# A change to a kernel

A Trainium2 kernel in raw Bass. Each change is traced through the code before it is run; then its result is given, and at the end why.

## The inputs

From the reference program:

~~~python
kernel_name = 'mk_gnn_preln_d4_gnn_r64_3d1b52'
~~~

The reference program's inputs, by name, type and shape:

~~~text
x: float32 [100000, 64]
src: int32 [50000]
dst: int32 [50000]
edge_attr_64: float32 [50000, 64]
L0_gnn_W3: float32 [128, 64]
L0_gnn_b3: float32 [128]
L0_gnn_W4: float32 [64, 128]
L0_gnn_b4: float32 [64]
L1_gnn_W: float32 [64, 64]
L1_gnn_b: float32 [64]
L1_gnn_eps: float32 []
L2_gnn_attn_w: float32 [1, 128]
L2_gnn_temp: float32 [9]
~~~

## The kernel

This version passes the check below. Parts that the changes do not touch are left out, as marked.

~~~python
_N, _E, _D = 100000, 50000, 64
def _build(nc, x, src, dst, edge_attr, W3, b3, W4, b4, W1, b1, eps, attn_w, temp, out):
    import math
    from contextlib import ExitStack
    import concourse.bass as bass
    from concourse import mybir
    f32, f16, i32 = mybir.dt.float32, mybir.dt.float16, mybir.dt.int32
    ALU = mybir.AluOpType
    ACT = mybir.ActivationFunctionType
    AXX = mybir.AxisListType.X
    ds = bass.ds
    P = 128
    N, E, D = _N, _E, _D
    HID = W3.shape[0]
    CH = 14
    NCH = 28
    COLS = CH * NCH
    EP = P * COLS
    assert EP >= E and NCH % 2 == 0
# ... lines 20 to 23 left out
    AW = D + 3
    REG = EP + 1
# ... lines 26 to 41 left out
    with ctx:
        def sb(name, shape, dt=f32):
            return ctx.enter_context(nc.sbuf_tensor(name, shape, dt))
        def sem(name):
            return ctx.enter_context(nc.semaphore(name))
        def dram(name, shape, dt=f32):
            return nc.dram_tensor(name, shape, dt, kind="Internal").ap()
        tab_a = dram("tab_a", [N + EP, D])
        tab_b = dram("tab_b", [N + EP, D])
        tab_c = dram("tab_c", [N + EP, D])
        tab_d = dram("tab_d", [N + REG, AW])
        tab_e = dram("tab_e", [N + REG, D])
        alt_d = dram("alt_d", [REG, AW])
        alt_e = dram("alt_e", [REG, D])
        raw = dram("raw", [EP, D])
        attr = dram("attr", [EP, D])
        seatmap = dram("seatmap", [NHI * LOB, 1])
        lookup = dram("lookup", [NHI * LOB, 2])
        flagtab = dram("flagtab", [EP, 1])
        counts = dram("counts", [P, 1])
        widths = dram("widths", [5, P, 1])
        widest = dram("widest", [5, 1])
        X = sb("X", [P, XC, D])
        colS = sb("colS", [P, COLS])
        mx = sb("mx", [P, COLS])
        dst_gat = sb("dst_gat", [P, COLS], i32)
# ... lines 68 to 74 stand in the diff
        pen = sb("pen", [P, COLS])
        ends = sb("ends", [P, COLS])
        goes = sb("goes", [P, COLS])
        front = sb("front", [P, COLS])
        after = sb("after", [P, COLS])
        tend = sb("tend", [P, COLS])
        dinv = sb("dinv", [P, XC])
        dnorm = sb("dnorm", [P, XC])
        snE = sb("snE", [P, COLS])
        s2V = dst_gat.bitcast(f32)
        s2E = eidx.bitcast(f32)
        tmpA = sb("tmpA", [P, COLS])
        tmpB = sb("tmpB", [P, COLS])
        c0 = sb("c0", [P, 1])
        allc = sb("allc", [P, 1])
        noend = sb("noend", [P, 1])
        cc = sb("cc", [P, 1])
        cn = sb("cn", [P, 2])
        base = sb("base", [P, 1])
        wc = sb("wc", [P, 8])
        p512 = sb("p512", [P, 1], i32)
        fr = sb("fr", [P, 8])
        fidx = sb("fidx", [P, 8], i32)
        F_DST, F_SEAT, F_TAB, F_SEAT_W, F_TAB_W, F_OUT, F_TSEAT, F_TTAB = range(8)
        WI = sb("WI", [1, 16], i32)
        WB = sb("WB", [P, 16])
        wcol = sb("wcol", [P, 1])
        offs = sb("offs", [P, 1])
        shortI = sb("shortI", [1, 1], i32)
# ... lines 104 to 124 left out
        G = sb("G", [P, 2, CH, AW])
        idxs = sb("idxs", [P, 2, CH], i32)
# ... lines 127 to 146 left out
        rowsD = sb("rowsD", [P, CH, AW])
        rowsE = sb("rowsE", [P, CH, D])
# ... lines 149 to 154 left out
        FR = sb("FR", [P, 2, AW])
# ... lines 156 to 167 left out
        dst0, next0, prev0, src0 = (early(k).bitcast(i32) for k in range(4))
        cont0, goes0, place0, after0, hm, tm, HT, clsadd, at0 = (early(k) for k in range(4, 13))
        placeI, end0, hi0, lo0 = (early(k).bitcast(i32) for k in range(13, 17))
        found = early(17, 2).rearrange("p (a b) -> p a b", b=2)
        live1, qs, live, depth, flags, got, pos = (early(k) for k in range(19, 26))
        pays, steps_of = [early(26), early(27)], [early(28).bitcast(i32), early(29).bitcast(i32)]
        bit = early(30).bitcast(i32)
        list1, dist1, listI = early(31), early(32).bitcast(i32), early(33).bitcast(i32)
        key, code, keys = early(34).bitcast(i32), early(35), [early(36), early(37)]
# ... lines 177 to 183 left out
        iotaN = flat[:, 53 * COLS:53 * COLS + LOB].bitcast(i32)
# ... lines 185 to 187 left out
        row_be = [rowsB, rowsE]
        row_d = [rowsD, G[:, 0, :, :]]
# ... lines 190 to 200 left out
        dve_step = sem("dve_step")
        pool_step = sem("pool_step")
# ... lines 203 to 228 left out
        gathered = [sem("gathered0"), sem("gathered1")]
        gathered3 = [sem("gathered3_0"), sem("gathered3_1")]
        used = [sem("used0"), sem("used1")]
        raw_ready = sem("raw_ready")
        raw_stored = [sem("raw_stored0"), sem("raw_stored1")]
# ... lines 234 to 259 left out
        f_stored = sem("f_stored")
# ... lines 261 to 265 left out
        class Reached:
            def __init__(self, eng, name, start=0):
                self.eng, self.reg = eng, eng.alloc_register(name)
                eng.reg_mov(self.reg, start)
            def more(self, n):
                self.eng.reg_add(self.reg, self.reg, n)
                return self.reg
            def skip(self, n):
                self.eng.reg_add(self.reg, self.reg, n)
        FIRST = 1
        sp_waited, pool_waited, pe_waited = sem("sp_waited"), sem("pool_waited"), sem("pe_waited")
        def cols(t, c, n=CH):
            return t[:, ds(c * n, n)]
        def seats(table, first, c):
            return table[first:first + EP, :].rearrange("(p j) f -> p j f", p=P)[:, ds(c * CH, CH), :]
        def nodes(table, first):
            return table[ds(first, TILE), :].rearrange("(p j) f -> p j f", p=P)
# ... lines 283 to 293 left out
        def _(sp):
            r_used = [Reached(sp, f"sp_used{s}", FIRST) for s in (0, 1)]
# ... lines 296 to 319 left out
            for t, z in ((tab_d, N + ZERO), (alt_d, ZERO), (tab_e, N + ZERO), (alt_e, ZERO)):
                sp.dma_start(t[z:z + 1, :], zrow[:, 0:t.shape[1]]).then_inc(zeros_stored, 16)
            def load_tiles(first, last):
                with sp.Fori(first, last) as i:
                    for s in (0, 1):
                        sp.wait_ge(x_free[s], r_xf[s].reg)
                        sp.sem_inc(sp_waited, 1)
                        r_xf[s].skip(1)
# ... lines 328 to 336 left out
            for s in (0, 1):
                sp.wait_ge(x_free[s], r_xf[s].reg)
                sp.sem_inc(sp_waited, 1)
                r_xf[s].skip(1)
                sp.dma_start(xin[:, s, :, :], nodes(x, TILES[NT - 2 + s])).then_inc(x_loaded[s], 16)
            for s in (0, 1):
                sp.wait_ge(x_free[s], r_xf[s].reg)
# ... lines 344 to 355 left out
            r_fs = Reached(sp, "sp_fs")
            r_st = {k: Reached(sp, f"sp_stored_{k}", FIRST) for k in "abc"}
            for k, t in (("a", tab_a), ("b", tab_b), ("c", tab_c)):
                if k == "c":
                    sp.wait_ge(attr_stored[0], 16 * NCH)
                    sp.wait_ge(attr_stored[1], 16 * NCH)
                sp.wait_ge(stored[k], r_st[k].more(16 * NCH))
                sp.sem_inc(sp_waited, 1)
                sp.wait_ge(f_stored, r_fs.more(16))
                sp.sem_inc(sp_waited, 1)
                with sp.Fori(0, NCH // 2) as i:
                    for s in (0, 1):
                        c = 2 * i + s
                        sp.wait_ge(used[s], r_used[s].reg)
                        sp.sem_inc(sp_waited, 1)
                        r_used[s].skip(1)
# ... lines 372 to 375 left out
        def _(pool):
            r_step = Reached(pool, "pool_steps")
            r_used = [Reached(pool, f"pool_used{s}", FIRST) for s in (0, 1)]
            r_raw = [Reached(pool, f"pool_raw{s}", FIRST) for s in (0, 1)]
# ... lines 380 to 384 left out
            r_fs = Reached(pool, "pool_fs")
# ... lines 386 to 389 left out
            def last_row(table):
                pool.reg_add(bound, zero, table.shape[0] - 1)
            def gather(to, table, index, s):
                pool.indirect_dma_start(to, None, table, bass.IndirectOffsetOnAxis(ap=index, axis=0),
                                        bounds_check=bound, oob_is_err=False).then_inc(s, 16)
            def scatter(table, index, frm, s):
                pool.indirect_dma_start(table, bass.IndirectOffsetOnAxis(ap=index, axis=0), frm, None,
                                        bounds_check=bound, oob_is_err=False).then_inc(s, 16)
            pool.iota(placeI[:, :], pattern=[[1, COLS]], base=0, channel_multiplier=COLS).then_inc(pool_step, 1)
            pool.wait_ge(pool_step, r_step.more(1))
            pool.sem_inc(pool_waited, 1)
            pool.iota(p512[:, :], pattern=[[1, 1]], base=0, channel_multiplier=512).then_inc(pool_step, 1)
            pool.wait_ge(pool_step, r_step.more(1))
            pool.sem_inc(pool_waited, 1)
            pool.iota(iotaN, pattern=[[1, LOB]], base=0, channel_multiplier=LOB).then_inc(pool_step, 1)
            pool.wait_ge(pool_step, r_step.more(1))
            pool.sem_inc(pool_waited, 1)
            pool.iota(iota16[:, :], pattern=[[1, LOB]], base=0, channel_multiplier=0,
                      allow_small_or_imprecise_dtypes=True).then_inc(pool_step, 1)
            pool.wait_ge(pool_step, r_step.more(1))
            pool.sem_inc(pool_waited, 1)
            pool.memset(ident[:, :], 0.0).then_inc(pool_step, 1)
            pool.wait_ge(pool_step, r_step.more(1))
            pool.sem_inc(pool_waited, 1)
            pool.affine_select(out=ident[:, :], in_=ident[:, :], compare_op=ALU.not_equal, fill=1.0,
                               base=0, pattern=[[-1, P]], channel_multiplier=1).then_inc(pool_step, 1)
            pool.wait_ge(pool_step, r_step.more(1))
# ... lines 417 to 420 left out
            last_row(seatmap)
            with pool.Fori(0, NCH // 2) as i:
                for s in (0, 1):
                    pool.tensor_copy(idxs[:, s, :], cols(end0, 2 * i + s))
                    pool.tensor_copy(vals[:, s, :], cols(place0, 2 * i + s)).then_inc(pool_step, 1)
                    pool.wait_ge(pool_step, r_step.more(1))
                    pool.sem_inc(pool_waited, 1)
                    last_row(seatmap)
                    for j in range(CH):
                        scatter(seatmap, idxs[:, s, j:j + 1], vals[:, s, j:j + 1], seated[s])
# ... lines 431 to 434 left out
            last_row(lookup)
            with pool.Fori(0, NCH // 2) as i:
                for s in (0, 1):
                    pool.tensor_copy(idxs[:, s, :], cols(src0, 2 * i + s)).then_inc(pool_step, 1)
                    pool.wait_ge(pool_step, r_step.more(1))
                    pool.sem_inc(pool_waited, 1)
                    last_row(lookup)
                    for j in range(CH):
                        gather(pair[:, s, j, :], lookup, idxs[:, s, j:j + 1], found_some[s])
                for s in (0, 1):
                    pool.wait_ge(found_some[s], r_fs2[s].more(16 * CH))
                    pool.sem_inc(pool_waited, 1)
                    pool.tensor_copy(found[:, ds((2 * i + s) * CH, CH), :], pair[:, s, :, :]).then_inc(pool_step, 1)
                    pool.wait_ge(pool_step, r_step.more(1))
# ... lines 449 to 454 left out
            with pool.Fori(0, LEVELS + 1):
# ... lines 456 to 466 left out
                last_row(flagtab)
                short_cols = pool.value_load(shortI[0:1, 0:1], min_val=0, max_val=COLS)
                with pool.Fori(0, NCH // 2) as i:
                    with pool.If(i * (2 * CH) < short_cols):
                        for s in (0, 1):
                            pool.tensor_copy(idxs[:, s, :], cols(listI, 2 * i + s)).then_inc(pool_step, 1)
                            pool.wait_ge(pool_step, r_step.more(1))
                            pool.sem_inc(pool_waited, 1)
                            last_row(flagtab)
                            for j in range(CH):
                                gather(look[:, s, j:j + 1], flagtab, idxs[:, s, j:j + 1], looked[s])
                        for s in (0, 1):
                            pool.wait_ge(looked[s], r_lk[s].more(16 * CH))
                            pool.sem_inc(pool_waited, 1)
                            pool.tensor_copy(cols(got, 2 * i + s), look[:, s, :]).then_inc(pool_step, 1)
                            pool.wait_ge(pool_step, r_step.more(1))
# ... lines 483 to 485 left out
            last_row(x)
            for j in range(COLS):
                gather(X[:, j, :], x, dst_gat[:, j:j + 1], x_gathered)
                if j % (2 * CH) == 2 * CH - 1:
                    pool.wait_ge(x_gathered, 16 * (j + 1))
            gather(X[:, FC, :], x, fidx[:, F_DST:F_DST + 1], x_gathered)
            r_ag = [Reached(pool, f"pool_ag{h}") for h in (0, 1)]
            r_as = [Reached(pool, f"pool_as{h}") for h in (0, 1)]
            half = CH // 2
            def attr_rows(c, first):
                pool.tensor_copy(idxs[:, 0, :], cols(eidx, c)).then_inc(pool_step, 1)
                pool.wait_ge(pool_step, r_step.more(1))
                pool.sem_inc(pool_waited, 1)
                last_row(edge_attr)
                for h in (0, 1):
                    if not first:
                        pool.wait_ge(attr_stored[h], r_as[h].more(16))
                        pool.sem_inc(pool_waited, 1)
                    for j in range(h * half, h * half + half):
                        gather(G[:, 1, j, 0:D], edge_attr, idxs[:, 0, j:j + 1], attr_gathered[h])
                for h in (0, 1):
                    pool.wait_ge(attr_gathered[h], r_ag[h].more(16 * half))
                    pool.sem_inc(pool_waited, 1)
                    pool.dma_start(attr.rearrange("(p j) f -> p j f", p=P)[:, ds(c * CH + h * half, half), :],
                                   G[:, 1, h * half:h * half + half, 0:D]).then_inc(attr_stored[h], 16)
            attr_rows(0, True)
            with pool.Fori(1, NCH) as c:
# ... lines 513 to 550 stand in the diff
                    pool.sem_inc(pool_waited, 1)
# ... lines 552 to 562 stand in the diff
            front_rows(tab_a, F_TAB_W, fown[:, 0, :])
            pool.wait_ge(stored["a"], r_stored["a"].more(16 * NCH))
            pool.sem_inc(pool_waited, 1)
            pool.wait_ge(dense_stored["a"][0], FIRST + 16 * NT // 2)
            pool.wait_ge(dense_stored["a"][1], FIRST + 16 * NT // 2)
            pool.sem_inc(pool_waited, 1)
            pool.wait_ge(dense_stored["d"][0], FIRST + 16 * NT // 2)
            pool.wait_ge(dense_stored["d"][1], FIRST + 16 * NT // 2)
            pool.sem_inc(pool_waited, 1)
            sweep(tab_a, idxA, D)
            front_sums(raw, F_SEAT, F_TSEAT, D)
            front_rows(tab_b, F_TAB_W, rowsB[:, 0, :])
            pool.wait_ge(stored["b"], r_stored["b"].more(16 * NCH))
            pool.sem_inc(pool_waited, 1)
            pool.wait_ge(dense_stored["b"][0], FIRST + 16 * NT // 2)
            pool.wait_ge(dense_stored["b"][1], FIRST + 16 * NT // 2)
            pool.sem_inc(pool_waited, 1)
            sweep(tab_b, idxA, D)
            front_sums(raw, F_SEAT, F_TSEAT, D)
            front_rows(tab_c, F_TAB_W, rowsC[:, 0, :])
            pool.wait_ge(stored["c"], r_stored["c"].more(16 * NCH))
            pool.sem_inc(pool_waited, 1)
            pool.wait_ge(dense_stored["c"][0], FIRST + 16 * NT // 2)
            pool.wait_ge(dense_stored["c"][1], FIRST + 16 * NT // 2)
# ... lines 587 to 593 stand in the diff
            pool.wait_ge(step_done, r_sd.more(1))
            pool.sem_inc(pool_waited, 1)
            with pool.Fori(0, K2 // 2) as n:
                for table, to, k, at, last, put in ((tab_d, alt_d, 2 * n + 1, F_SEAT, F_TSEAT, F_SEAT_W),
# ... lines 598 to 607 stand in the diff
            pool.wait_ge(dense_stored["e"][1], FIRST + 16 * NT // 2)
            pool.sem_inc(pool_waited, 1)
            with pool.Fori(0, K3 // 2) as n:
                for table, to, k, at, last, put in ((tab_e, alt_e, 2 * n + 1, F_SEAT, F_TSEAT, F_SEAT_W),
# ... lines 612 to 620 stand in the diff
                scatter(out, dst_out[:, j:j + 1], X[:, j, :], final_stored)
            scatter(out, fidx[:, F_OUT:F_OUT + 1], X[:, FC, :], final_stored)
            pool.wait_ge(final_stored, 16 * (COLS + 1))
        @block.scalar
        def _(act):
            r_var = Reached(act, "act_var")
            r_rows = Reached(act, "act_rows")
            r_raw = Reached(act, "act_raw")
            r_rt = Reached(act, "act_rt")
            r_hid = Reached(act, "act_hid")
            r_dif = Reached(act, "act_dif")
            def root(R):
                act.wait_ge(var_ready, r_var.more(1))
                nc.scalar.activation(lnw[:, 4, 0:R], lnw[:, 3, 0:R], ACT.Sqrt, bias=lneps[:, 0:1],
                                     scale=1.0 / D).then_inc(sd_ready, 1)
            def turn_copy(R, T=TR):
                q = R // 2
                for a, b in ((0, min(q, 4)), (4, q)):
                    if b > a:
                        act.wait_ge(rowsT_ready, r_rt.more(1))
                        last = nc.scalar.activation(hT[:, a:b, :].rearrange("p a b -> p (a b)"),
# ... lines 642 to 656 left out
            def store_rows(to, frm, s):
                act.wait_ge(rows_ready, r_rows.more(1))
                act.dma_start(to, frm).then_inc(s, 16)
            def store_raw(to, s, W):
                act.wait_ge(raw_ready, r_raw.more(1))
                act.dma_start(to, G[:, s, :, 0:W]).then_inc(raw_stored[s], 16)
# ... lines 663 to 665 left out
            for s in (0, 1):
                act.sem_inc(raw_stored[s], FIRST)
# ... lines 668 to 675 left out
            def conv_rows(s):
                act.wait_ge(dense_stored["e"][s], r_be[s].reg)
                r_be[s].skip(16)
# ... lines 679 to 684 left out
            def store_d(s, first):
                store_rows(nodes(tab_d, first), row_d[s][:, :, :], dense_stored["d"][s])
# ... lines 687 to 689 left out
            def store_e(s, first):
                act.wait_ge(rows_ready, r_rows.more(1))
                act.dma_start(nodes(out, first), xout[:, s, :, :]).then_inc(out_stored[s], 16)
                act.dma_start(nodes(tab_e, first), row_be[s][:, :, :]).then_inc(dense_stored["e"][s], 16)
# ... lines 694 to 696 left out
            def dense_half(s, now, before, o, other):
                root(CH)
                turn_copy(CH, TR_OF[o])
                r_conv.skip(1)
# ... lines 701 to 716 left out
            with act.Fori(1, NT // 2 - 1) as i:
# ... lines 718 to 734 left out
            nc.scalar.activation(tmpB[:, :], tmpA[:, :], ACT.Sqrt).then_inc(sd_ready, 1)
            act.wait_ge(var_ready, r_var.more(1))
            nc.scalar.activation(tmpB[:, :], tmpA[:, :], ACT.Sqrt, bias=1.0).then_inc(sd_ready, 1)
            act.wait_ge(var_ready, r_var.more(1))
            nc.scalar.activation(tmpB[:, :], snE[:, :], ACT.Sqrt).then_inc(sd_ready, 1)
            with act.Fori(0, NCH) as c:
# ... lines 741 to 743 left out
            with act.Fori(0, NCH // 2) as i:
# ... lines 745 to 749 left out
            with act.Fori(0, NCH // 2) as i:
# ... lines 751 to 755 left out
            with act.Fori(0, NCH // 2) as i:
                for s in (0, 1):
# ... lines 758 to 760 left out
                    store_rows(seats(tab_d, N, 2 * i + s), rowsD[:, :, :], stored["d"])
            turn_copy(2)
            root(2)
            def step_d(table, first, k):
                wide_to = act.value_load(WI[0:1, ds(k, 1)], min_val=0, max_val=COLS)
                with act.Fori(0, NCH // 2) as i:
                    with act.If(i * (2 * CH) < wide_to):
                        for s in (0, 1):
                            exps()
                            store_raw(seats(table, first, 2 * i + s), s, AW)
# ... lines 771 to 774 left out
            with act.Fori(0, K2 // 2) as n:
                step_d(alt_d, 0, 2 * n + 1)
                step_d(tab_d, N, 2 * n + 2)
            with act.Fori(0, NCH) as c:
                root(CH)
                store_rows(seats(tab_e, N, c), rowsE[:, :, :], stored["e"])
            root(2)
            def step_e(table, first, k):
                wide_to = act.value_load(WI[0:1, ds(k, 1)], min_val=0, max_val=COLS)
                with act.Fori(0, NCH // 2) as i:
                    with act.If(i * (2 * CH) < wide_to):
                        for s in (0, 1):
                            store_raw(seats(table, first, 2 * i + s), s, D)
            with act.Fori(0, K3 // 2) as n:
                step_e(alt_e, 0, 2 * n + 1)
                step_e(tab_e, N, 2 * n + 2)
        @block.tensor
        def _(pe):
# ... lines 793 to 832 left out
            def turn_one(to, frm, n):
                pe.wait_ge(to_turn, r_turn.more(1))
                pe.sem_inc(pe_waited, 1)
                nc.tensor.transpose(to, frm, ident[0:n, 0:n]).then_inc(turned, 1)
# ... lines 837 to 857 left out
            with pe.Fori(0, NCH - 2):
# ... lines 859 to 874 left out
            r_rows.skip(1)
            dense_linear(1)
            with pe.Fori(0, NT // 2 - 1):
                dense_products(0)
                r_rows.skip(2)
                dense_linear(0)
                dense_products(1)
                r_rows.skip(2)
                dense_linear(1)
            def carry_turns(W):
                turn_one(MI[0:W, 0:P], tcar[:, 0:W], P)
                turn_one(MI[:, 128:128 + W], IT[0:W, :], W)
            with pe.Fori(0, NCH):
# ... lines 888 to 895 left out
            with pe.Fori(0, NCH):
# ... lines 897 to 907 left out
            with pe.Fori(0, K2):
# ... lines 909 to 913 left out
            with pe.Fori(0, K3):
                carry_turns(D)
        @block.vector
        def _(dve):
# ... lines 918 to 932 left out
            r_fs = Reached(dve, "dve_fs")
            steps = [0]
            def nth():
                steps[0] += 1
                return steps[0]
            def fresh():
                dve.sem_clear(dve_step)
                steps[0] = 0
            for s in (0, 1):
                dve.sem_inc(used[s], FIRST)
                dve.sem_inc(x_free[s], FIRST)
            v.memset(src0, -1)
            v.memset(dst0, PAD)
            v.memset(next0, PAD)
            v.memset(prev0, PAD).then_inc(dve_step, 1)
            dve.wait_ge(dve_step, nth())
            dve.sem_inc(cleared, 1)
            v.memset(zrow[:, :], 0.0).then_inc(dve_step, 1)
            dve.wait_ge(dve_step, nth())
            v.memset(zrow[:, AW - 1:AW], 1.0).then_inc(dve_step, 1)
            dve.wait_ge(dve_step, nth())
            dve.sem_inc(zeros_ready, 1)
# ... lines 955 to 960 stand in the diff
            v.memset(dinv[:, :], 0.0)
            v.memset(dnorm[:, :], 0.0)
            v.memset(WB[:, :], float(COLS))
            v.memset(tmpB[:, :], 0.0)
            v.memset(depth, 0.0)
            v.memset(got, 0.0)
            v.memset(offs[:, :], float(ZERO))
            v.memset(fm[:, :], 0.0).then_inc(dve_step, 1)
            dve.wait_ge(dve_step, nth())
            dve.wait_ge(iotas, 1)
            v.tensor_copy(smap, iotaN).then_inc(dve_step, 1)
            dve.wait_ge(dve_step, nth())
            dve.sem_inc(map_cleared, 1)
            dve.wait_ge(loaded, 16 * 20)
            v.tensor_tensor(cont0, dst0, prev0, ALU.is_equal)
            v.tensor_tensor(goes0, dst0, next0, ALU.is_equal)
            v.tensor_scalar(place0, placeI, float(N), None, ALU.add)
            v.tensor_scalar(eps1[:, :], eps1[:, :], 1.0, None, ALU.add).then_inc(dve_step, 1)
            dve.wait_ge(dve_step, nth())
            v.scalar_tensor_tensor(end0, goes0, float(BIG), dst0, ALU.mult, ALU.add).then_inc(dve_step, 1)
# ... lines 981 to 985 left out
            v.tensor_tensor_scan(tmpA[:, :], goes0, tmpB[:, :], 1.0, ALU.mult, ALU.add)
            v.tensor_tensor_scan(after0[:, ::-1], goes0[:, ::-1], tmpB[:, ::-1], 1.0, ALU.mult, ALU.add).then_inc(dve_step, 1)
            dve.wait_ge(dve_step, nth())
            v.tensor_tensor(allc[:, :], tmpA[:, COLS - 2:COLS - 1], c0[:, :], ALU.mult)
            v.tensor_copy(noend[:, :], tmpA[:, COLS - 1:COLS])
            v.tensor_copy(hm[:, 0:1], c0[:, :])
            v.tensor_scalar(hm[:, 1:COLS], tmpA[:, 0:COLS - 1], c0[:, 0:1], None, ALU.mult)
# ... lines 993 to 1024 left out
            v.tensor_tensor_scan(tmpA[:, :], cont0, tmpB[:, :], 0.0, ALU.mult, ALU.add).then_inc(dve_step, 1)
            dve.wait_ge(dve_step, nth())
            v.tensor_copy(fm[:, 0:1], tmpA[:, COLS - 1:COLS]).then_inc(dve_step, 1)
# ... lines 1028 to 1051 left out
            with dve.Fori(1, NCH) as c:
                fresh()
                v.tensor_copy(chn[:, 0, :], cols(hi0, c))
                v.tensor_copy(chn[:, 1, :], cols(lo0, c)).then_inc(dve_step, 1)
# ... lines 1056 to 1062 left out
            def norm(xr, to, R):
# ... lines 1064 to 1081 left out
                v.scalar_tensor_tensor(to, xm[:, 0:R, :], 0.0, wide(rs), ALU.max, ALU.mult).then_inc(dve_step, 1)
# ... lines 1083 to 1085 left out
            def dots(to, R):
                for k in (0, 1):
                    v.tensor_tensor(xm[:, 0:R, :], to[:, :, 0:D], flat_rows(attn[:, k * D:(k + 1) * D], R),
                                    ALU.mult).then_inc(dve_step, 1)
                    dve.wait_ge(dve_step, nth())
                    v.tensor_reduce(to[:, :, D + k:D + k + 1], xm[:, 0:R, :], AXX, ALU.add).then_inc(dve_step, 1)
                    dve.wait_ge(dve_step, nth())
            def attention_row(to, xr, R):
                dots(to, R)
                v.scalar_tensor_tensor(xr, to[:, :, 0:D], tempb[:, 0:1], xr, ALU.mult, ALU.add).then_inc(dve_step, 1)
# ... lines 1096 to 1102 left out
            def dense_a(s):
                dve.wait_ge(x_loaded[s], r_xl[s].more(16))
                dve.wait_ge(dense_stored["c"][s], r_dc[s].reg)
                r_dc[s].skip(16)
# ... lines 1107 to 1110 left out
            def dense_c(s):
                xs = xin[:, s, :, :]
                r_conv.skip(1)
# ... lines 1114 to 1119 left out
            def dense_d(s):
                xs = xin[:, s, :, :]
                after_linear(xs, CH, TR_OF[s])
                dve.wait_ge(dense_stored["d"][s], r_dd[s].reg)
                r_dd[s].skip(16)
# ... lines 1125 to 1127 left out
            def dense_e(s):
# ... lines 1129 to 1131 left out
                dve.wait_ge(out_stored[s], r_do[s].reg)
                r_do[s].skip(16)
# ... lines 1134 to 1150 left out
            def stage_d(xr, R, ready):
                after_linear(xr, R)
                dve.wait_ge(stored["d"], r_stored["d"].reg)
                if ready is rows_ready:
                    r_stored["d"].skip(16)
                norm(xr, rowsD[:, 0:R, 0:D], R)
                attention_row(rowsD[:, 0:R, :], xr, R)
                dve.sem_inc(ready, 1)
            def stage_e(xr, R, ready):
                norm(xr, rowsE[:, 0:R, :], R)
                v.scalar_tensor_tensor(xr, rowsE[:, 0:R, :], mixb[:, 0:1], xr, ALU.mult, ALU.add).then_inc(dve_step, 1)
# ... lines 1162 to 1173 left out
            def dense_pairs(n):
                with dve.Fori(0, n):
# ... lines 1176 to 1231 left out
            def stretch(frm, dist):
                v.tensor_copy(pays[0], frm)
# ... lines 1234 to 1302 left out
            def in_order(pay, to):
                a, b = keys
                v.tensor_tensor(a.bitcast(i32), key, pay, ALU.bitwise_or).then_inc(dve_step, 1)
# ... lines 1306 to 1314 left out
                v.tensor_single_scalar(to, sorted_key.bitcast(i32), (1 << 18) - 1, op=ALU.bitwise_and).then_inc(dve_step, 1)
# ... lines 1316 to 1320 left out
            v.tensor_single_scalar(hi0, sorted_key.bitcast(i32), 18, op=ALU.logical_shift_right)
            v.tensor_single_scalar(lo0, sorted_key.bitcast(i32), 27, op=ALU.logical_shift_right).then_inc(dve_step, 1)
# ... lines 1323 to 1338 left out
            v.tensor_scalar(tmpA[:, :], clsP, 7.0, None, ALU.is_equal).then_inc(dve_step, 1)
            dve.wait_ge(dve_step, nth())
            v.tensor_copy(goes[:, 0:COLS - 1], cont[:, 1:COLS])
            v.tensor_tensor(after[:, :], after[:, :], tmpA[:, :], ALU.max)
# ... lines 1343 to 1346 left out
            v.tensor_tensor_scan(tmpA[:, :], goes[:, :], tmpB[:, :], 1.0, ALU.mult, ALU.add)
# ... lines 1348 to 1351 left out
            v.tensor_scalar(front[:, 0:1], tmpA[:, 0:1], -1.0, 1.0, ALU.mult, ALU.add)
            v.tensor_tensor(front[:, 1:COLS], tmpA[:, 0:COLS - 1], tmpA[:, 1:COLS], ALU.subtract).then_inc(dve_step, 1)
# ... lines 1354 to 1357 left out
            def at_one(to, where, arr):
                v.tensor_tensor(tmpA[:, :], where[:, :], arr, ALU.mult).then_inc(dve_step, 1)
                dve.wait_ge(dve_step, nth())
                v.tensor_reduce(to, tmpA[:, :], AXX, ALU.add).then_inc(dve_step, 1)
                dve.wait_ge(dve_step, nth())
            def at_front(to, arr):
                at_one(to, front, arr)
# ... lines 1365 to 1384 left out
            v.tensor_scalar(fidx[:, F_TAB_W:F_TAB_W + 1], fr[:, 5:6], float(N), None, ALU.add)
            v.scalar_tensor_tensor(fidx[:, F_OUT:F_OUT + 1], fr[:, 3:4], float(BIG), fr[:, 2:3],
                                   ALU.mult, ALU.add)
            v.tensor_scalar(tmpA[:, :], ends[:, :], float(-BIG), float(BIG), ALU.mult, ALU.add).then_inc(dve_step, 1)
            dve.wait_ge(dve_step, nth())
            v.scalar_tensor_tensor(tmpA[:, :], front[:, :], float(BIG), tmpA[:, :], ALU.mult, ALU.add).then_inc(dve_step, 1)
            dve.wait_ge(dve_step, nth())
            v.tensor_tensor(dst_out[:, :], dstP, tmpA[:, :], ALU.add)
# ... lines 1393 to 1423 left out
            v.tensor_tensor(idxA[:, :], code, pays[1], ALU.add).then_inc(dve_step, 1)
# ... lines 1425 to 1434 left out
            v.tensor_tensor_scan(tmpA[:, :], cont[:, :], tmpB[:, :], 0.0, ALU.mult, ALU.add).then_inc(dve_step, 1)
            dve.wait_ge(dve_step, nth())
            v.scalar_tensor_tensor(tmpA[:, :], front[:, :], cc[:, 0:1], tmpA[:, :], ALU.mult, ALU.add).then_inc(dve_step, 1)
# ... lines 1438 to 1454 left out
            v.tensor_scalar(tmpA[:, :], tmpB[:, :], -1.0, 1.0, ALU.mult, ALU.add).then_inc(dve_step, 1)
            dve.wait_ge(dve_step, nth())
            v.tensor_tensor(tmpA[:, :], tmpA[:, :], dnorm[:, 0:COLS], ALU.mult).then_inc(dve_step, 1)
            dve.wait_ge(dve_step, nth())
            v.tensor_tensor(dnorm[:, 0:COLS], tmpA[:, :], tmpB[:, :], ALU.add).then_inc(dve_step, 1)
# ... lines 1460 to 1472 left out
            with dve.Fori(0, NCH) as c:
# ... lines 1474 to 1476 left out
                dve.wait_ge(stored["a"], r_stored["a"].reg)
                r_stored["a"].skip(16)
                stage_a(xcols(c), chn[:, 0, :], CH, rows_ready)
            dve.wait_ge(stored["a"], r_stored["a"].reg)
# ... lines 1481 to 1484 left out
            dve.wait_ge(f_stored, r_fs.more(16))
# ... lines 1486 to 1488 left out
            def sums(s, W, go):
                for j in range(CH):
                    before = carry[:, 0:W] if j == 0 else G[:, s, j - 1, 0:W]
                    v.scalar_tensor_tensor(G[:, s, j, 0:W], before, go[:, j:j + 1], G[:, s, j, 0:W],
                                           ALU.mult, ALU.add).then_inc(dve_step, 1)
                    dve.wait_ge(dve_step, nth())
                v.tensor_copy(carry[:, 0:W], G[:, s, CH - 1, 0:W]).then_inc(dve_step, 1)
                dve.wait_ge(dve_step, nth())
            def chain(s, W, go):
                for j in range(CH):
                    before = carry[:, 0:W] if j == 0 else G[:, s, j - 1, 0:W]
                    v.scalar_tensor_tensor(G[:, s, j, 0:W], before, go[:, j:j + 1], G[:, s, j, 0:W],
# ... lines 1501 to 1503 left out
                v.tensor_copy(carry[:, 0:W], G[:, s, CH - 1, 0:W]).then_inc(dve_step, 1)
                dve.wait_ge(dve_step, nth())
            def carry_in(W):
                dve.wait_ge(f_gathered, r_fg.more(32))
                to_pe()
                v.memset(TF[0:W, 0:1], 0.0)
                v.tensor_tensor_scan(TF[0:W, 1:P + 1], allcT[0:W, :], MI[0:W, 0:P], 0.0,
                                     ALU.mult, ALU.add).then_inc(dve_step, 1)
                dve.wait_ge(dve_step, nth())
                v.tensor_tensor(IT[0:W, :], TF[0:W, 0:P], c0T[0:W, :], ALU.mult).then_inc(dve_step, 1)
                dve.wait_ge(dve_step, nth())
                to_pe()
                v.tensor_tensor(FR[:, 0, 0:W], FR[:, 0, 0:W], MI[:, 128:128 + W], ALU.add).then_inc(dve_step, 1)
                dve.wait_ge(dve_step, nth())
            def stage_b(m, o, dv, R, ready, s=None):
                v.tensor_tensor(agg[:, 0:R, :], m, o, ALU.add).then_inc(dve_step, 1)
                dve.wait_ge(dve_step, nth())
                if s is not None:
                    dve.sem_inc(used[s], 1)
# ... lines 1523 to 1525 left out
                dve.wait_ge(stored["b"], r_stored["b"].reg)
                if s is not None:
                    r_stored["b"].skip(16)
# ... lines 1529 to 1534 left out
            with dve.Fori(0, NCH // 2) as i:
                fresh()
                for s in (0, 1):
                    c = 2 * i + s
                    v.tensor_copy(chn[:, 0, :], cols(cont, c))
                    v.tensor_copy(chn[:, 1, :], dinv[:, ds(c * CH, CH)]).then_inc(dve_step, 1)
                    dve.wait_ge(dve_step, nth())
                    dve.wait_ge(gathered[s], r_gat[s].more(16 * CH * (1)))
                    chain(s, D, chn[:, 0, :])
                    dve.wait_ge(own_loaded[s], r_own[s].more(16))
                    stage_b(G[:, s, :, 0:D], own[:, s, :, :], chn[:, 1, :], CH,
                            rows_ready, s)
            carry_in(D)
            stage_b(FR[:, :, 0:D], fown[:, :, :], dinv[:, FC:XC], 2, f_ready)
            v.tensor_copy(fown[:, :, :], rowsB[:, 0:2, :]).then_inc(dve_step, 1)
            dve.wait_ge(dve_step, nth())
            dve.wait_ge(f_stored, r_fs.more(16))
            def stage_c(m, o, dv, xr, R, ready, s=None):
                v.tensor_tensor(agg[:, 0:R, :], m, o, ALU.add).then_inc(dve_step, 1)
                dve.wait_ge(dve_step, nth())
                if s is not None:
                    dve.sem_inc(used[s], 1)
# ... lines 1557 to 1562 left out
                dve.wait_ge(stored["c"], r_stored["c"].reg)
                if s is not None:
                    r_stored["c"].skip(16)
# ... lines 1566 to 1568 left out
            with dve.Fori(0, NCH // 2) as i:
                fresh()
                for s in (0, 1):
                    c = 2 * i + s
                    v.tensor_copy(chn[:, 0, :], cols(cont, c))
                    v.tensor_copy(chn[:, 1, :], dinv[:, ds(c * CH, CH)]).then_inc(dve_step, 1)
                    dve.wait_ge(dve_step, nth())
                    dve.wait_ge(gathered[s], r_gat[s].more(16 * CH))
                    chain(s, D, chn[:, 0, :])
                    dve.wait_ge(own_loaded[s], r_own[s].more(16))
                    stage_c(G[:, s, :, 0:D], own[:, s, :, :], chn[:, 1, :], xcols(c), CH,
                            rows_ready, s)
            carry_in(D)
            stage_c(FR[:, :, 0:D], fown[:, :, :], dinv[:, FC:XC], X[:, FC:XC, :], 2, f_ready)
            v.tensor_copy(fown[:, :, :], rowsC[:, 0:2, :]).then_inc(dve_step, 1)
            dve.wait_ge(dve_step, nth())
            dve.wait_ge(f_stored, r_fs.more(16))
            begin()
            with dve.Fori(0, NCH // 2) as i:
                fresh()
                for s in (0, 1):
                    c = 2 * i + s
                    g = G[:, s, :, 0:D]
                    v.tensor_copy(chn[:, 0, :], cols(cont, c)).then_inc(dve_step, 1)
                    dve.wait_ge(dve_step, nth())
                    dve.wait_ge(ea_loaded[s], r_ea[s].more(16))
                    dve.wait_ge(gathered[s], r_gat[s].more(16 * CH))
# ... lines 1596 to 1605 left out
                    dve.sem_inc(used[s], 1)
                    stage_d(xcols(c), CH, rows_ready)
                    v.tensor_copy(cols(s2V, c), rowsD[:, :, D + 1]).then_inc(dve_step, 1)
                    dve.wait_ge(dve_step, nth())
            carry_in(D)
            v.scalar_tensor_tensor(agg[:, 0:2, :], fown[:, :, :], eps1[:, 0:1], FR[:, :, 0:D],
# ... lines 1612 to 1615 left out
            v.tensor_copy(fm[:, 2:3], rowsD[:, 0, D + 1:D + 2]).then_inc(dve_step, 1)
            dve.wait_ge(dve_step, nth())
            def spread():
                v.copy_predicated(s2V[:, :], front[:, :].bitcast(i32),
                                  fm[:, 2:3].to_broadcast([P, COLS])).then_inc(dve_step, 1)
                dve.wait_ge(dve_step, nth())
                v.tensor_tensor(tmpA[:, :], s2V[:, :], ends[:, :], ALU.mult).then_inc(dve_step, 1)
                dve.wait_ge(dve_step, nth())
                v.tensor_tensor_scan(s2E[:, ::-1], goes[:, ::-1], tmpA[:, ::-1], 0.0, ALU.mult, ALU.add).then_inc(dve_step, 1)
                dve.wait_ge(dve_step, nth())
                v.tensor_copy(fm[:, 0:1], s2E[:, 0:1]).then_inc(dve_step, 1)
                dve.wait_ge(dve_step, nth())
                to_pe()
                v.memset(row[:, 0, P:P + 1], 0.0)
                v.tensor_tensor_scan(row[:, 0, 0:P][:, ::-1], noendT[:, ::-1], MI[0:1, 0:P][:, ::-1], 0.0,
                                     ALU.mult, ALU.add).then_inc(dve_step, 1)
                dve.wait_ge(dve_step, nth())
                v.tensor_copy(row[:, 1, 0:P], row[:, 0, 1:P + 1]).then_inc(dve_step, 1)
                dve.wait_ge(dve_step, nth())
                to_pe()
                v.tensor_copy(fm[:, 1:2], MI[:, 128:129]).then_inc(dve_step, 1)
                dve.wait_ge(dve_step, nth())
                v.scalar_tensor_tensor(s2E[:, :], after[:, :], fm[:, 1:2], s2E[:, :], ALU.mult, ALU.add).then_inc(dve_step, 1)
                dve.wait_ge(dve_step, nth())
# ... lines 1640 to 1653 stand in the diff
                v.tensor_copy(wcol[:, :], WB[:, ds(k, 1)])
                v.tensor_copy(wk[:, :], tempb[:, ds(k, 1)]).then_inc(dve_step, 1)
                dve.wait_ge(dve_step, nth())
                v.memset(ms[:, 0:1], NEG).then_inc(dve_step, 1)
                dve.wait_ge(dve_step, nth())
                begin()
                wide_to = dve.value_load(WI[0:1, ds(k, 1)], min_val=0, max_val=COLS)
                with dve.Fori(0, NCH // 2) as i:
                    with dve.If(i * (2 * CH) < wide_to):
                        fresh()
                        for s in (0, 1):
                            c = 2 * i + s
                            g = G[:, s, :, :]
                            r1, s1, e0, e1, a, p, rd, rw = (sm[:, n, :] for n in range(8))
                            v.tensor_copy(chn[:, 0, :], cols(cont, c))
                            v.tensor_copy(chn[:, 1, :], cols(s2E, c))
                            v.tensor_copy(chn[:, 2, :], cols(pen, c)).then_inc(dve_step, 1)
                            dve.wait_ge(dve_step, nth())
                            dve.wait_ge(gathered[s], r_gat[s].more(16 * CH))
                            v.reciprocal(r1, g[:, :, D + 2]).then_inc(dve_step, 1)
                            dve.wait_ge(dve_step, nth())
# ... lines 1675 to 1689 left out
                            v.tensor_copy(cols(mx, c), ms[:, 1:CH + 1])
# ... lines 1691 to 1701 left out
                            v.tensor_tensor(cols(s2V, c), g[:, :, D + 1], rd, ALU.mult)
# ... lines 1703 to 1706 left out
                            dve.sem_inc(used[s], 1)
# ... lines 1708 to 1755 left out
                v.tensor_scalar(FR[:, 0, :], FR[:, 0, :], fm[:, 6:7], None, ALU.mult).then_inc(dve_step, 1)
                dve.wait_ge(dve_step, nth())
                v.scalar_tensor_tensor(FR[:, 0, :], MI[:, 128:128 + AW], fm[:, 7:8], FR[:, 0, :],
                                       ALU.mult, ALU.add).then_inc(dve_step, 1)
                dve.wait_ge(dve_step, nth())
                dve.sem_inc(f_ready, 1)
                v.reciprocal(fm[:, 4:5], FR[:, 0, D + 2:D + 3]).then_inc(dve_step, 1)
                dve.wait_ge(dve_step, nth())
                v.tensor_tensor(fm[:, 2:3], fm[:, 4:5], FR[:, 0, D + 1:D + 2], ALU.mult).then_inc(dve_step, 1)
                dve.wait_ge(dve_step, nth())
                v.tensor_tensor(fm[:, 4:5], fm[:, 4:5], wk[:, :], ALU.mult).then_inc(dve_step, 1)
                dve.wait_ge(dve_step, nth())
                v.scalar_tensor_tensor(X[:, FC, :], FR[:, 0, 0:D], fm[:, 4:5], X[:, FC, :],
                                       ALU.mult, ALU.add).then_inc(dve_step, 1)
                dve.wait_ge(dve_step, nth())
                next_seats()
                spread()
                dve.wait_ge(f_stored, r_fs.more(16))
            with dve.Fori(1, K2 + 1) as k:
                fresh()
                step_d(k)
            with dve.Fori(0, NCH) as c:
                fresh()
                dve.wait_ge(stored["e"], r_stored["e"].reg)
# ... lines 1780 to 1786 stand in the diff
            begin()
            def step_e(k):
                v.tensor_copy(wcol[:, :], WB[:, ds(k, 1)])
                v.tensor_copy(wk[:, :], mixb[:, ds(k, 1)]).then_inc(dve_step, 1)
                dve.wait_ge(dve_step, nth())
                begin()
                wide_to = dve.value_load(WI[0:1, ds(k, 1)], min_val=0, max_val=COLS)
                with dve.Fori(0, NCH // 2) as i:
                    with dve.If(i * (2 * CH) < wide_to):
                        fresh()
                        for s in (0, 1):
                            c = 2 * i + s
                            g = G[:, s, :, 0:D]
                            v.tensor_copy(chn[:, 0, :], cols(cont, c))
                            v.tensor_copy(chn[:, 2, :], dnorm[:, ds(c * CH, CH)])
                            v.tensor_copy(chn[:, 1, :], cols(snE, c)).then_inc(dve_step, 1)
                            dve.wait_ge(dve_step, nth())
                            dve.wait_ge(gathered3[s], r_gat3[s].more(16 * CH))
                            v.tensor_tensor(g, g, wide(chn[:, 1, :]), ALU.mult).then_inc(dve_step, 1)
                            dve.wait_ge(dve_step, nth())
# ... lines 1807 to 1812 left out
                            dve.sem_inc(used[s], 1)
                fresh()
                carry_in(D)
                v.tensor_scalar(FR[:, 0, 0:D], FR[:, 0, 0:D], dnorm[:, FC:FC + 1], None, ALU.mult).then_inc(dve_step, 1)
# ... lines 1817 to 1819 left out
                v.scalar_tensor_tensor(X[:, FC, :], FR[:, 0, 0:D], wk[:, 0:1], X[:, FC, :],
                                       ALU.mult, ALU.add).then_inc(dve_step, 1)
                dve.wait_ge(dve_step, nth())
                dve.wait_ge(f_stored, r_fs.more(16))
            with dve.Fori(1, K3 + 1) as k:
# ... lines 1825 to 1846 left out
~~~

## The check

Each version is built for the chip and then run in the instruction-level simulator with its race detector on. The run must end, and the outputs must be finite and agree with the reference within bounds. A version can fail by a data race, a semaphore race, a deadlock, NaN or inf, wrong values, a read of memory that it has not written, or a refusal by the build. The simulator fills memory that was never written with NaN and refuses most reads of bytes that still belong to an earlier tile.

## Change 1, to the kernel above

~~~diff
--- before.py
+++ after.py
@@ -68,7 +68,7 @@
         eidx = sb("eidx", [P, COLS], i32)
         dst_out = sb("dst_out", [P, COLS], i32)
         idxA = sb("idxA", [P, COLS], i32)
-        idxC = sb("idxC", [P, COLS], i32)
+        idxC = sb("idxC", [P, COLS + CH], i32)
         szf = sb("szf", [P, COLS])
         place = sb("place", [P, COLS])
         cont = sb("cont", [P, COLS])
@@ -513,38 +513,42 @@
                 attr_rows(c, False)
             for h in (0, 1):
                 pool.wait_ge(attr_stored[h], 16 * NCH)
+            def next_indices(idx, c, s):
+                pool.tensor_copy(idxs[:, s, :], cols(idx, c)).then_inc(pool_step, 1)
+            def indices_there():
+                pool.wait_ge(pool_step, r_step.more(1))
+                pool.sem_inc(pool_waited, 1)
+            def chunk(table, idx, W, c, s, done, more=True):
+                pool.wait_ge(used[s], r_used[s].reg)
+                pool.sem_inc(pool_waited, 1)
+                r_used[s].skip(1)
+                pool.wait_ge(raw_stored[s], r_raw[s].reg)
+                pool.sem_inc(pool_waited, 1)
+                r_raw[s].skip(16)
+                indices_there()
+                for j in range(CH):
+                    gather(G[:, s, j, 0:W], table, idxs[:, s, j:j + 1], done[s])
+                    if j == 0 and more:
+                        next_indices(idx, c + 1, 1 - s)
             def sweep(table, idx, W):
-                with pool.Fori(0, NCH // 2) as i:
+                last_row(table)
+                next_indices(idx, 0, 0)
+                with pool.Fori(0, NCH // 2 - 1) as i:
                     for s in (0, 1):
-                        pool.wait_ge(used[s], r_used[s].reg)
-                        pool.sem_inc(pool_waited, 1)
-                        r_used[s].skip(1)
-                        pool.wait_ge(raw_stored[s], r_raw[s].reg)
-                        pool.sem_inc(pool_waited, 1)
-                        r_raw[s].skip(16)
-                        pool.tensor_copy(idxs[:, s, :], cols(idx, 2 * i + s)).then_inc(pool_step, 1)
-                        pool.wait_ge(pool_step, r_step.more(1))
-                        pool.sem_inc(pool_waited, 1)
-                        last_row(table)
-                        for j in range(CH):
-                            gather(G[:, s, j, 0:W], table, idxs[:, s, j:j + 1], gathered[s])
+                        chunk(table, idx, W, 2 * i + s, s, gathered)
+                chunk(table, idx, W, NCH - 2, 0, gathered)
+                chunk(table, idx, W, NCH - 1, 1, gathered, False)
             def narrow_sweep(table, k, W, done):
                 wide_to = pool.value_load(WI[0:1, ds(k, 1)], min_val=0, max_val=COLS)
+                next_indices(idxC, 0, 0)
+                pool.wait_ge(f_stored, r_fs.more(16))
+                pool.sem_inc(pool_waited, 1)
+                last_row(table)
                 with pool.Fori(0, NCH // 2) as i:
                     with pool.If(i * (2 * CH) < wide_to):
                         for s in (0, 1):
-                            pool.wait_ge(used[s], r_used[s].reg)
-                            pool.sem_inc(pool_waited, 1)
-                            r_used[s].skip(1)
-                            pool.wait_ge(raw_stored[s], r_raw[s].reg)
-                            pool.sem_inc(pool_waited, 1)
-                            r_raw[s].skip(16)
-                            pool.tensor_copy(idxs[:, s, :], cols(idxC, 2 * i + s)).then_inc(pool_step, 1)
-                            pool.wait_ge(pool_step, r_step.more(1))
-                            pool.sem_inc(pool_waited, 1)
-                            last_row(table)
-                            for j in range(CH):
-                                gather(G[:, s, j, 0:W], table, idxs[:, s, j:j + 1], done[s])
+                            chunk(table, idxC, W, 2 * i + s, s, done)
+                indices_there()
             def front_sums(table, at, last, W):
                 for s in (0, 1):
                     pool.wait_ge(raw_stored[s], r_raw[s].reg)
@@ -552,11 +556,13 @@
                 last_row(table)
                 gather(tcar[:, 0:W], table, fidx[:, last:last + 1], f_gathered)
                 gather(FR[:, 0, 0:W], table, fidx[:, at:at + 1], f_gathered)
-            def front_rows(table, col, frm):
+            def front_put(table, col, frm):
                 pool.wait_ge(f_ready, r_fr.more(1))
                 pool.sem_inc(pool_waited, 1)
                 last_row(table)
                 scatter(table, fidx[:, col:col + 1], frm, f_stored)
+            def front_rows(table, col, frm):
+                front_put(table, col, frm)
                 pool.wait_ge(f_stored, r_fs.more(16))
                 pool.sem_inc(pool_waited, 1)
             r_stored = {k: Reached(pool, f"pool_stored_{k}", FIRST) for k in "abcde"}
@@ -587,7 +593,7 @@
             pool.sem_inc(pool_waited, 1)
             sweep(tab_c, idxA, D)
             front_sums(raw, F_SEAT, F_TSEAT, D)
-            front_rows(tab_d, F_TAB_W, rowsD[:, 0, :])
+            front_put(tab_d, F_TAB_W, rowsD[:, 0, :])
             pool.wait_ge(stored["d"], r_stored["d"].more(16 * NCH))
             pool.sem_inc(pool_waited, 1)
             pool.wait_ge(zeros_stored, 64)
@@ -598,10 +604,12 @@
                                                     (alt_d, tab_d, 2 * n + 2, F_TAB, F_TTAB, F_TAB_W)):
                     narrow_sweep(table, k, AW, gathered)
                     front_sums(to, at, last, AW)
-                    front_rows(to, put, FR[:, 0, :])
+                    front_put(to, put, FR[:, 0, :])
                     pool.wait_ge(step_done, r_sd.more(1))
                     pool.sem_inc(pool_waited, 1)
-            front_rows(tab_e, F_TAB_W, rowsE[:, 0, :])
+            pool.wait_ge(f_stored, r_fs.more(16))
+            pool.sem_inc(pool_waited, 1)
+            front_put(tab_e, F_TAB_W, rowsE[:, 0, :])
             pool.wait_ge(stored["e"], r_stored["e"].more(16 * NCH))
             pool.sem_inc(pool_waited, 1)
             pool.wait_ge(dense_stored["e"][0], FIRST + 16 * NT // 2)
@@ -612,9 +620,11 @@
                                                     (alt_e, tab_e, 2 * n + 2, F_TAB, F_TTAB, F_TAB_W)):
                     narrow_sweep(table, k, D, gathered3)
                     front_sums(to, at, last, D)
-                    front_rows(to, put, FR[:, 0, 0:D])
+                    front_put(to, put, FR[:, 0, 0:D])
                     pool.wait_ge(step_done, r_sd.more(1))
                     pool.sem_inc(pool_waited, 1)
+            pool.wait_ge(f_stored, r_fs.more(16))
+            pool.sem_inc(pool_waited, 1)
             pool.wait_ge(final_ready, 1)
             last_row(out)
             for j in range(COLS):
@@ -955,6 +965,7 @@
             for k, w in enumerate(mix):
                 v.memset(mixb[:, k:k + 1], w)
             v.memset(lneps[:, :], LN_EPS)
+            v.memset(idxC[:, COLS:COLS + CH], 0)
             v.memset(rowsD[:, :, AW - 1:AW], 1.0)
             v.memset(FR[:, :, :], 0.0)
             v.memset(X[:, FC + 1:XC, :], 0.0)
@@ -1640,14 +1651,14 @@
             def next_seats():
                 v.scalar_tensor_tensor(tmpA[:, :], colS[:, :], wcol[:, 0:1], szf[:, :], ALU.is_lt, ALU.mult).then_inc(dve_step, 1)
                 dve.wait_ge(dve_step, nth())
-                v.tensor_scalar(idxC[:, :], tmpA[:, :], offs[:, 0:1], None, ALU.add).then_inc(dve_step, 1)
+                v.tensor_scalar(idxC[:, 0:COLS], tmpA[:, :], offs[:, 0:1], None, ALU.add).then_inc(dve_step, 1)
                 dve.wait_ge(dve_step, nth())
                 v.tensor_scalar(offs[:, :], offs[:, :], -1.0, float(N + 2 * ZERO), ALU.mult, ALU.add).then_inc(dve_step, 1)
                 dve.wait_ge(dve_step, nth())
                 dve.sem_inc(step_done, 1)
             spread()
             dve.wait_ge(f_stored, r_fs.more(16))
-            v.tensor_copy(idxC[:, :], idxA[:, :]).then_inc(dve_step, 1)
+            v.tensor_copy(idxC[:, 0:COLS], idxA[:, :]).then_inc(dve_step, 1)
             dve.wait_ge(dve_step, nth())
             dve.sem_inc(step_done, 1)
             def step_d(k):
@@ -1780,7 +1791,7 @@
                 r_stored["e"].skip(16)
                 stage_e(xcols(c), CH, rows_ready)
             dve.wait_ge(stored["e"], r_stored["e"].reg)
-            v.tensor_copy(idxC[:, :], idxA[:, :]).then_inc(dve_step, 1)
+            v.tensor_copy(idxC[:, 0:COLS], idxA[:, :]).then_inc(dve_step, 1)
             dve.wait_ge(dve_step, nth())
             stage_e(X[:, FC:XC, :], 2, f_ready)
             dve.wait_ge(f_stored, r_fs.more(16))
~~~

### Trace

1. Inventory of the diff, in order.
   - `idxC` grows from COLS=392 to 406 int32 columns (56 bytes a partition).
   - `next_indices`, `indices_there` and `chunk` are new. They touch `idxs[:, s, :]`, `pool_step`, `used`, `raw_stored` and the gather semaphore.
   - `sweep` sets the bound once, copies slot 0 first, runs 13 looped pairs, then two static chunks.
   - `narrow_sweep` copies chunk 0, waits `f_stored`, loops over 14 guarded pairs, and ends in `indices_there()`.
   - `front_rows` splits into `front_put` (no completion wait) plus the wait. The d and e uses become `front_put`, with two waits added after the loops.
   - DVE: a memset of `idxC[:, 392:406]`, and three writes narrowed to `0:COLS`.

2. Shapes of the prefetch. In `sweep` the loop covers c=0..25 and copies chunk 1..26. Static chunk 26 copies 27, and chunk 27 has `more=False`. In `narrow_sweep` the last possible trip is i=13, s=1, c=27, which copies chunk 28: columns 392..405. These exist in the widened tensor, so the access stays in bounds.

3. Are columns 392..405 written before that read? `v.memset(idxC[:, COLS:COLS + CH], 0)` comes ahead of the `fm` memset that signals `dve_step`, long before DVE's `step_done`, on which Pool waits. They become indices of no gather, because the next sweep copies slot 0 afresh. The narrowed DVE writes match `tmpA` and `idxA` in width.

4. `pool_step` counts. `sweep` has 1 + 26 + 1 = 28 copies and 28 `indices_there` waits. `narrow_sweep` with t live trips has 1 + 2t copies and 2t + 1 waits. Each copy follows the preceding wait, so one increment at most is outstanding. With t=0 the single final wait takes the single copy. The counts balance.

5. Does the trailing prefetch's read of `idxC` meet DVE's `next_seats` write? The final `indices_there()` waits for that copy. `front_sums` then issues its gathers, and DVE's `carry_in` waits `f_gathered` before `next_seats`. The next step's first copy follows Pool's `step_done` wait. For e, the DVE copy of `idxA` is waited on before `stage_e` raises `f_ready`, on which `front_put` waits. The reads and writes of `idxC` are ordered.

6. `f_stored` counts. The d phase has 1 + K2 scatters; its waits are K2 inside `narrow_sweep` plus one after the loop. The e phase has 1 + K3 against K3 + 1. Pool waits for each scatter before the next one, so no increment can stand in for another. The scattered row is read from the next table only after `pool.wait_ge(f_stored, r_fs.more(16))`, which precedes the first gather. DVE also waits `f_stored` at a step's end, before its next step can alter FR.

7. Could the new order deadlock? Within `step_d` and `step_e`, `step_done` comes from `next_seats`, ahead of DVE's own `f_stored` wait. Pool issues the scatter before waiting `step_done`. The scatter needs only `f_ready`, already raised. No cycle appears. For step_e the line that raises `f_ready` lies among those left out, and it is not touched.

8. Bound register. `last_row` now runs once per sweep. Nothing inside `chunk` calls `last_row`, and the guarded body does not alter `bound`. Fourteen gathers already used one setting in the old loop. The register still holds the right table limit.

9. The new write to `idxs[:, 1 - s, :]`. Formerly the copy into slot s came after `pool.wait_ge(used[s], r_used[s].reg)`. DVE raises `used[s]` only after waiting for all 14 gathers of that slot, so every earlier reader of `idxs[:, s, :]` had completed.
   Now take chunk 0 (s=0): its first gather goes out, then chunk 1's indices go to slot 1. The earlier readers of slot 1 finished in an earlier phase.
   Chunk 1 (s=1): `used[1]`, `raw_stored[1]` and `pool_step` are waited on, gather j=0 is issued, then `next_indices(idx, 2, 0)` writes `idxs[:, 0, :]`. The readers of that slot are chunk 0's fourteen gathers, signalled by `gathered[0]`. Which wait covers them?

10. Candidates for that order.
    - `used[1]` at chunk 1 is the seed or an earlier phase's release; it says nothing of chunk 0.
    - `raw_stored[1]` concerns the other slot too.
    - `pool_step` covers chunk 1's index copy, not chunk 0's gathers.
    - `used[0]` for chunk 0 is first awaited in chunk 2, after the copy was issued.
    At c=14 (s=0) the copy of chunk 15 overwrites slot 1, read by chunk 13, while `used[0]` proves only chunk 12 consumed. At c=26 the copy of 27 meets chunk 25's gathers the same way. `narrow_sweep` repeats it on every live trip after the first chunk.

11. Does Pool program order close it? The index may well be consumed while Pool generates the descriptors, since the Trainium skill's DMA page puts software generation on a pair of Q7 cores. Its GPSIMD page, however, states that consecutive Pool instructions are no barrier between the cores: a core starts the next instruction when its own share is done. The copy runs on all eight cores, each on its 16 partitions, whereas generation runs on a pair. Cores outside that pair may overwrite partitions 32..127 of slot 0 while the pair still reads indices. One interposed gather adds no wait for the others. The skill does not say when an indirect DMA's index read ends. On the printed lines only the gather's completion would prove it, and that is not awaited.

12. Ranking. Counts, bounds, phase boundaries and the deferred scatter wait all close. The open place is the overwrite of the other slot's indices, first met at chunk 1 of the first sweep and recurring in every later sweep. Values may still come out right if indices are consumed early, so the expected failure is a report of unordered accesses rather than a wrong number. The doubt left is whether the index read counts as ordered on the Pool queue. The forecast is a data race on `idxs`.

Verdict before the run: it fails with a data race (chance of passing: 45 in 100).

### Result

The version failed with a data race.

~~~text
RaceCondition: Single-core race (core 0)
WRITE(idxs) without proper synchronization with prior op READ(idxs) that updates gathered0 to 16, but this WRITE only waited on gathered0 >= 0.
Prior Instruction I-1215 :  PL DMACopy out=[dt.float32@G_set:[[1876, 128], [1, 64]]] in=[dt.float32@tab_a_set:[[64, 150176], [1, 64]], dt.int32@idxs_set:[[28, 128], [1, 1]], R[Pool_pool_bound]] queue=qPoolDynamic mode=Copy oob_is_err=False cce_op=AluOpType.bypass single_packet=False ant_dge_precooked=False  update:S[gathered0]+=16
Current Instruction I-1250 :  PL TensorCopy out=[dt.int32@idxs_set:[[28, 128], [1, 14]]] in=[dt.int32@idxA_set:R[Pool_tmp_1257][[392, 128], [1, 14]]]  update:S[pool_step]++1
~~~

## Trying a fix

Step 9 found it. I-1215 is chunk 0's first gather from `tab_a`, reading slot 0 of `idxs` and raising `gathered0` to 16. I-1250 is chunk 1's `next_indices` copy from `idxA` into that slot, with `gathered0` waited only to 0. Later chunks, narrow sweeps included, need the same wait.

~~~diff
--- before.py
+++ after.py
@@ -516,4 +516,7 @@
             def next_indices(idx, c, s):
                 pool.tensor_copy(idxs[:, s, :], cols(idx, c)).then_inc(pool_step, 1)
+            r_gt = r_ag
+            for h in (0, 1):
+                pool.reg_mov(r_gt[h].reg, 0)
             def indices_there():
                 pool.wait_ge(pool_step, r_step.more(1))
@@ -529,6 +532,9 @@
                 for j in range(CH):
                     gather(G[:, s, j, 0:W], table, idxs[:, s, j:j + 1], done[s])
-                    if j == 0 and more:
-                        next_indices(idx, c + 1, 1 - s)
+                r_gt[s].skip(16 * CH)
+                if more:
+                    pool.wait_ge(done[1 - s], r_gt[1 - s].reg)
+                    pool.sem_inc(pool_waited, 1)
+                    next_indices(idx, c + 1, 1 - s)
             def sweep(table, idx, W):
                 last_row(table)
@@ -616,4 +622,6 @@
             pool.wait_ge(dense_stored["e"][1], FIRST + 16 * NT // 2)
             pool.sem_inc(pool_waited, 1)
+            for h in (0, 1):
+                pool.reg_mov(r_gt[h].reg, 0)
             with pool.Fori(0, K3 // 2) as n:
                 for table, to, k, at, last, put in ((tab_e, alt_e, 2 * n + 1, F_SEAT, F_TSEAT, F_SEAT_W),
~~~

Each copy now follows all 14 completions, 224 counts, of the slot it overwrites, yet still precedes that slot's `used` wait. Those gathers are already issued, so no cycle appears, and later increments follow the wait. The finished `r_ag` registers are reused, reset for `gathered` and again for `gathered3`. The risks are a wait for 0 at a first chunk, the likely zero start of `gathered3`, and a fault elsewhere in the deferred `f_stored` waits. Chance of passing: 82 in 100.

The patched version passed the check.

The run confirms that the patch cures the reported race. It was not run on a chip. It gives up the overlap of the copy with the current chunk's last thirteen gather issues. The opening copies, `next_indices(idx, 0, 0)` and `next_indices(idxC, 0, 0)`, gained no wait directly before them. After a narrow sweep with a live trip, its last chunk has already waited on `done[0]`; after a sweep, their order rests on the `raw_stored` waits in `front_sums`, and part of that chain lies in left-out lines. The zero start of `gathered3` was a guess at left-out lines; neither register reset was tested alone.

## Why change 1 failed

The deciding rule comes from the message: for the checker, a gather's read of its indices ends with the gather's semaphore, and Pool order is no substitute. Before the change the copy into slot s stood behind `pool.wait_ge(used[s], r_used[s].reg)`, and DVE raises `used[s]` only after that slot's gathers. Harm on a chip is not settled: Pool cores are not held together between instructions, but late index reads are unproved.

The trace in hindsight. Steps 9, 10 and 12 decided it and hold: they found the missing wait and placed its first failure. The counts of steps 4 and 6 also hold on a recount.

The result settles step 12's doubt: the checker does not take Pool queue order as ending the index read. Step 11's picture of the pair of cores reading late remains unproved for a chip, and the patched version's pass does not bear on it.

Step 7 rested on a left-out `f_ready` line for step_e, and step 9's earlier readers of slot 1 partly on left-out lines. Step 5 named `carry_in` as the wait on `f_gathered` before `next_seats`, but the printed part of DVE's `step_d` shows no `carry_in`, and `step_e`'s lines between its FR scaling and its last FR use are left out, so that order was not shown.

To carry over. When an index copy is moved ahead into the other slot of a double buffer, check that a wait or an explicit drain which proves that slot's gathers complete still comes before the copy; here the current slot's `used` and `raw_stored` waits say nothing of the other slot's latest gathers.
